# A change to a kernel

A Trainium2 kernel in raw Bass. Each change is traced through the code before it is run; then its result is given, and at the end why.

## The inputs

From the reference program:

~~~python
kernel_name = 'mk_xattn_seq_d1_seqx_r2_03d48e'
~~~

The reference program's inputs, by name, type and shape:

~~~text
x: float32 [4, 1024, 1024]
ctx_2048: float32 [4, 1601, 1024]
mask_Bx1xSxS2_ff0: float32 [4, 1, 1024, 1601]
L0_xattn_Wq: float32 [1024, 1024]
L0_xattn_bq: float32 [1024]
L0_xattn_Wk: float32 [1024, 256]
L0_xattn_bk: float32 [256]
L0_xattn_Wv: float32 [1024, 256]
L0_xattn_bv: float32 [256]
L0_xattn_Wo: float32 [1024, 1024]
L0_xattn_bo: float32 [1024]
L0_xattn_gamma: float32 [1024]
L0_xattn_beta: float32 [1024]
~~~

## The kernel

This version passes the check below. Parts that the changes do not touch are left out, as marked.

~~~python
from contextlib import ExitStack
import numpy as np
import concourse.bass as bass
from concourse import mybir
F32 = mybir.dt.float32
F32R = mybir.dt.float32r
ALU = mybir.AluOpType
ACT = mybir.ActivationFunctionType
P = 128
B, L, H = 4, 1024, 1024
S = 1601
NH, KVH, HD = 32, 8, 32
G = NH // KVH
KV = KVH * HD
KT = H // P
SCALE = float(HD) ** -0.5
# ... lines 17 to 26 stand in the diff
ST = -(-S // P)
SLAST = S - (ST - 1) * P
STACK = 3 * HD
SHIFT = STACK + 3
OQ = 256
MT = B * L // P
FMAX = 3.0e38
FAR = 1.0e37
SPAD = 1604
HALVES = ((0, 400, 400), (800, 1202, 402))
def xattn_program(nc, x, ctx_kv, mask, wq, bq, wk, bk, wv, bv, wo, bo, gamma, beta, out):
    x_flat = x.rearrange("b l h -> (b l) h")
    ctx_flat = ctx_kv.rearrange("b s h -> (b s) h")
# ... lines 40 to 46 stand in the diff
    r_dram = nc.dram_tensor("reciprocals", [NSTEP, G, LQ], F32, kind="Internal").ap()
    with ExitStack() as whole:
        ident = whole.enter_context(nc.sbuf_tensor("ident", [P, P], F32))
        mask_sum = whole.enter_context(nc.sbuf_tensor("mask_sum", [P, MT], F32))
        project(nc, x_flat, ctx_flat, mask_flat, wq, bq, wk, bk, wv, bv, q_dram, k_dram, v_dram, ident, mask_sum)
# ... lines 52 to 57 stand in the diff
        def sem(name):
            return held.enter_context(nc.semaphore(name))
# ... lines 60 to 114 stand in the diff
        full = [sb(f"full{i}", [P, XC]) for i in range(2)]
# ... lines 116 to 125 stand in the diff
        sum_done = sem("sum_done")
        sum_read = sem("sum_read")
        part_hi = sem("part_hi")
# ... lines 129 to 339 stand in the diff
    NROW = G * LQ // P
    LEAD = 6
    LAG = 2
    POOL = (0, 1, 3, 4, 6, 7, 9, 10)
    REST = tuple(st for st in range(ST) if st not in POOL)
    RINGS = (4, 2)
    SUMS_AT = 2
    PACE = [(1, 1, 0, 1) if st == SUMS_AT or (st - LAG) % ST in REST else (1, 0, 1, 0) for st in range(ST)]
    assert sum(map(sum, PACE)) == 2 * NROW
    MIXED_AT, DENOM_AT = 2, 3
    TURN_AT = 10
    NPOOL = len(POOL) - 1
    QB = 4
    NLT = LQ // P
    NB = L // LQ
    def ring(st):
        return (POOL, RINGS[0], 0) if st in POOL else (REST, RINGS[1], RINGS[0])
    def buffer(s, st):
        tiles, size, first = ring(st)
        return first + (s * len(tiles) + tiles.index(st)) % size
    def tile_before(s, st):
        tiles, size, _ = ring(st)
        n = s * len(tiles) + tiles.index(st) - size
        return n // len(tiles), tiles[n % len(tiles)]
    with ExitStack() as held:
        def sb(name, shape, dt=F32):
            return held.enter_context(nc.sbuf_tensor(name, shape, dt))
        def sem(name):
            return held.enter_context(nc.semaphore(name))
        q_sb = [sb(f"q_sb{i}", [SHIFT, G, LQ], F32R) for i in range(QB)]
        k_sb = [sb(f"k_sb{i}", [SHIFT, SPAD], F32R) for i in range(QB)]
        v_sb = [sb(f"v_sb{i}", [P, ST, HD]) for i in range(QB)]
        mask_max = sb("mask_max", [P, NLT, SPAD])
        mask_exp = sb("mask_exp", [P, NLT, S])
# ... lines 374 to 377 left out
        parts = sb("parts", [P, 3, NROW], F32R)
# ... lines 379 to 386 left out
        score = [held.enter_context(nc.psum_tensor(f"score{i}", [P, 2, 512], F32)) for i in range(2)]
        logit = [held.enter_context(nc.psum_tensor(f"logit{i}", [P, LQ], F32)) for i in range(2)]
        mixed = held.enter_context(nc.psum_tensor("mixed", [P, LQ], F32))
# ... lines 390 to 394 left out
        mask_in = [sem(f"mask_in{i}") for i in range(NLT)]
# ... lines 396 to 406 left out
        turn_done = sem("turn_done2")
# ... lines 408 to 410 left out
        exp_done = sem("exp_done")
# ... lines 412 to 417 left out
        mixed_stored = [sem(f"mixed_stored{i}") for i in range(2)]
        denom_stored = [sem(f"denom_stored{i}") for i in range(2)]
        LOGITS0, MIX0, MAX0 = QB * ST * G, QB * ST, 2 * NROW
        block = held.enter_context(nc.Block())
        @block.sync
        def _(sp):
            sp.wait_ge(flag_done, 1)
            any_mask = sp.value_load(flag[0:1, 0:1], min_val=0, max_val=1)
            def load_step(b, lq, n):
                a, j = b * NB + lq, n % QB
                step = a * KVH + n
                sp.wait_ge(logit_done, step * (ST * G) + ST * G)
                sp.sem_inc(sync_seen, 1)
                for r, part in enumerate((0, 1, 0)):
# ... lines 432 to 438 stand in the diff
                cols = slice(n * HD, (n + 1) * HD)
                sp.dma_start(v_sb[j][:, 0:ST - 1, :], v_dram[bass.ds(b * S, (ST - 1) * P), cols].rearrange("(t p) d -> p t d", p=P)).then_inc(v_in[j], 16)
                sp.dma_start(v_sb[j][0:SLAST, ST - 1, :], v_dram[bass.ds(b * S + (ST - 1) * P, SLAST), cols]).then_inc(v_in[j], 16)
            def load_mask(a, lt):
                sp.wait_ge(max_done, a * (2 * NROW * KVH) + 2 * G * (lt + 1))
                sp.sem_inc(sync_seen, 1)
                sp.dma_start(mask_max[:, lt, 0:S], mask_flat[bass.ds(a * LQ + lt * P, P), :]).then_inc(mask_in[lt], 16)
            def mask_landed(a, lt):
                sp.wait_ge(mask_in[lt], a * 16 + 16)
                sp.sem_inc(mask_ready[lt], KVH // QUAD)
            def load_mask_exp(a):
                with sp.If(any_mask > 0):
                    sp.wait_ge(logit_done, a * (KVH * ST * G) + LOGITS0)
                    sp.sem_inc(sync_seen, 1)
                    for lt in range(NLT):
                        sp.dma_start(mask_exp[:, lt, :], mask_flat[bass.ds(a * LQ + lt * P, P), :]).then_inc(mask_exp_in, 16)
            def shift(step, j):
                sp.wait_ge(turn_copied, step + 1)
                sp.sem_inc(sync_seen, 1)
# ... lines 458 to 460 left out
            def store(step, par):
                sp.wait_ge(mixed_copied, step + 1)
                sp.sem_inc(sync_seen, 1)
                sp.dma_start(a_dram[bass.ds(step, 1)].rearrange("a p l -> (a p) l"), mixed_sb[par][:]).then_inc(mixed_stored[par], 16)
                sp.wait_ge(denom_copied, step + 1)
                sp.sem_inc(sync_seen, 1)
                sp.dma_start(d_dram[bass.ds(step, 1)].rearrange("a h l -> (a h) l"), denom_sb[par][0:P:HD, :]).then_inc(denom_stored[par], 16)
            def batch(b, first=False, last=False):
                for lq in range(NB):
                    for n in range(KVH):
                        a = b * NB + lq
                        step = a * KVH + n
# ... lines 473 to 481 left out
                        final = last and lq == NB - 1
# ... lines 483 to 510 left out
        def _(pool):
# ... lines 512 to 519 left out
            def add(quad, s, n):
                step, st = quad * QUAD + s, POOL[n + 1]
                pool.wait_ge(exp_done, quad * (QUAD * ST * G) + (s * ST + st + 1) * G)
                if n == 0:
                    pool.wait_ge(denom_done, step + 1)
                    first = weights[buffer(s, POOL[0])]
                else:
                    pool.wait_ge(pool_added, step * NPOOL + n)
                    first = sum_pool[s % 2]
                nc.gpsimd.tensor_tensor(sum_pool[s % 2][:], first[:], weights[buffer(s, st)][:], ALU.add).then_inc(pool_added, 1)
            pool.wait_ge(flag_done, 1)
            any_mask = pool.value_load(flag[0:1, 0:1], min_val=0, max_val=1)
            with pool.Fori(0, NLQ) as a:
                with pool.If(any_mask > 0):
                    pool.wait_ge(mask_exp_in, a * (16 * NLT) + 16 * NLT)
                    pool.sem_inc(mask_exp_seen, 1)
                    nc.gpsimd.tensor_scalar(mask_exp[:], mask_exp[:], -FAR, None, ALU.max).then_inc(mask_exp_ready, KVH // QUAD)
                for q in range(KVH // QUAD):
                    for s in range(QUAD):
                        for n in range(NPOOL):
                            add(a * (KVH // QUAD) + q, s, n)
        @block.tensor
        def _(pe):
            pe.sem_inc(logit_done, LOGITS0)
            pe.sem_inc(mix_done, MIX0)
            pe.sem_inc(denom_done, 2)
            pe.wait_ge(const_done, 2 + 2 * QB)
            pe.wait_ge(count_done, 1)
            nc.tensor.matmul(denom[0:1, 0:1], count[:], ones[:, 0:1], start=True, stop=True).then_inc(total_done, 1)
            def scores(quad, m, j):
                buf, k = m // NROW % QB, m % NROW
                lt, h = k // G, k % G
                if k == 0 and j == 0:
                    pe.wait_ge(qk_in[buf], quad * 96 + 96 * (m // (NROW * QUAD) + 1))
                if not (isinstance(quad, int) and quad * QUAD * NROW + m == 0):
                    pe.wait_ge(max_done, quad * (2 * QUAD * NROW) + (2 * m + j - 1 + MAX0))
                s0, s1, w = HALVES[j]
                for c, start in enumerate((s0, s1)):
                    last = nc.tensor.matmul(score[j][:, c, 0:w], q_sb[buf][0:STACK, h, lt * P:(lt + 1) * P], k_sb[buf][0:STACK, start:start + w], start=True, stop=True)
                last.then_inc(score_done, 1)
            def turn(quad, s):
# ... lines 561 to 567 stand in the diff
                n = (s * ST + st) * G + h
                if st == 0 and h == 0:
                    pe.wait_ge(shift_in[s], quad * 48 + 48)
                    if masked:
                        pe.wait_ge(mask_exp_ready, quad + 1)
                if not (isinstance(quad, int) and quad == 0 and n < 2):
                    pe.wait_ge(exp_done, quad * (QUAD * ST * G) + (n - 1))
                if st == TURN_AT + 1 and h == 0:
                    step = quad * QUAD + s
                    pe.wait_ge(turn_copied, NSTEP if isinstance(step, int) and step == NSTEP - 1 else step + 2)
                w = min(P, S - st * P)
                keys = slice(st * P, st * P + w)
                bank = logit[h % 2]
                if masked:
                    for lt in range(NLT):
                        nc.tensor.matmul(bank[0:w, lt * P:(lt + 1) * P], mask_exp[:, lt, keys], ident[:], start=(lt == 0), stop=False, skip_group_check=True)
                nc.tensor.matmul(bank[0:w, :], k_sb[s][:, keys], q_sb[s][:, h, :], start=not masked, stop=True, skip_group_check=masked).then_inc(logit_done, 1)
            def sum_heads(out, lhs, rhs, w, start, stop, a=0, b=LQ):
                for h in range(G):
                    last = nc.tensor.matmul(out[h * HD:(h + 1) * HD, a:b], lhs, rhs[0:w, h, a:b], start=start, stop=stop, skip_group_check=b - a < LQ)
                return last
            def mix(quad, tile, a=0, b=LQ):
                s, st = tile // ST % QUAD, tile % ST
                if a == 0:
                    if st == 0:
                        pe.wait_ge(v_in[s], quad * 32 + 32)
                        if not (isinstance(quad, int) and quad * QUAD + s == 0):
                            pe.wait_ge(mixed_copied, quad * QUAD + s)
                    pe.wait_ge(exp_done, quad * (QUAD * ST * G) + (tile + 1) * G)
                w = min(P, S - st * P)
                last = sum_heads(mixed, v_sb[s][0:w, st, :], weights[buffer(s, st)], w, st == 0 and a == 0, st == ST - 1, a, b)
                if b == LQ:
                    last.then_inc(mix_done, 1)
            def total(quad, tile):
                s, st = tile // ST % QUAD, tile % ST
                if st == REST[0] and not (isinstance(quad, int) and quad * QUAD + s == 0):
                    pe.wait_ge(denom_copied, quad * QUAD + s)
                pe.wait_ge(exp_done, quad * (QUAD * ST * G) + (tile + 1) * G)
                w = min(P, S - st * P)
                sum_heads(denom, ones[0:w, :], weights[buffer(s, st)], w, st == REST[0], False)
            def denominators(step, par):
                pe.wait_ge(pool_added, step * NPOOL + NPOOL)
                sum_heads(denom, ones[:], sum_pool[par], P, False, True).then_inc(denom_done, 1)
# ... lines 611 to 656 left out
        def _(dve):
# ... lines 658 to 662 left out
            def maxima(quad, m, j):
# ... lines 664 to 672 left out
                s0, _, w = HALVES[j]
                half, whole = half_max[:, m % 2:m % 2 + 1], row_max[m // NROW % 2][:, h, lt:lt + 1]
# ... lines 675 to 708 left out
        def _(act):
# ... lines 710 to 712 left out
            def exponents(quad, s, st, h):
                n = (s * ST + st) * G + h
                before, old = tile_before(s, st)
# ... lines 716 to 754 left out
def output(nc, x_flat, wo, bo, gamma, beta, a_dram, d_dram, r_dram, out_flat):
    NT = OQ // P
    NOB = B * L // OQ
    with ExitStack() as held:
        def sb(name, shape, dt=F32):
            return held.enter_context(nc.sbuf_tensor(name, shape, dt))
        def sem(name):
            return held.enter_context(nc.semaphore(name))
# ... lines 763 to 776 left out
        acc = [held.enter_context(nc.psum_tensor(f"acc{i}", [P, 2, 512], F32)) for i in range(NT)]
        w_in, rows_in = sem("wo_in"), sem("rows_const_in")
        w_hi_done, w_lo_done = sem("wo_hi_done"), sem("wo_lo_done")
# ... lines 780 to 793 left out
        final = sem("final")
        stored = sem("out_stored")
        free = [sem(f"total_free{i}") for i in range(NT)]
        block = held.enter_context(nc.Block())
        @block.sync
        def _(sp):
            sp.dma_start(dens[:], d_dram.rearrange("a h l -> (a h l)").rearrange("(p n) -> p n", p=P)).then_inc(dens_in, 16)
            sp.dma_start(wo_raw[:], wo.rearrange("(t p) n -> p t n", p=P)).then_inc(w_in, 16)
            for row, src in ((bo_row, bo), (gamma_row, gamma), (beta_row, beta)):
                sp.dma_start(row[:], src.partition_broadcast(P)).then_inc(rows_in, 16)
            sp.wait_ge(dens_recip, 1)
            sp.dma_start(r_dram.rearrange("a h l -> (a h l)").rearrange("(p n) -> p n", p=P), dens[:]).then_inc(dens_out, 16)
            sp.wait_ge(dens_out, 16)
            def load_block(i, j):
                sp.wait_ge(a_lo_done, i * 2 + (j + 1))
                cols = slice(j * OQ, (j + 1) * OQ)
                sp.dma_start(a_in[j][:], a_dram[bass.ds(i * KVH, KVH), :, cols].rearrange("k p l -> p k l")).then_inc(a_landed[j], 16)
                for h in range(G):
                    sp.dma_start(r_in[j][h * HD:(h + 1) * HD], r_dram[bass.ds(i * KVH, KVH), h, cols].partition_broadcast(HD)).then_inc(a_landed[j], 16)
            def load_x(i, j):
                for t in range(NT):
                    sp.wait_ge(total_done, i * (2 * NT) + (j * NT + t + 1))
                    sp.dma_start(resid[t][:], x_flat[bass.ds(i * (2 * OQ) + (j * OQ + t * P), P), :]).then_inc(x_landed[t], 16)
            for j in range(2):
                load_block(0, j)
            with sp.Fori(0, NOB // 2 - 1) as i:
                for j in range(2):
                    load_x(i, j)
                    load_block(i + 1, j)
            for j in range(2):
                load_x(NOB // 2 - 1, j)
        @block.tensor
        def _(pe):
            pe.sem_inc(proj_done, 2 * NT)
            pe.wait_ge(w_lo_done, KVH)
            with pe.Fori(0, NOB // 2) as i:
                for j in range(2):
                    pe.wait_ge(a_lo_done, i * 2 + (j + 3))
                    for t in range(NT):
                        pe.wait_ge(total_done, i * (2 * NT) + (j * NT + t + 1))
                        cols = slice(t * P, (t + 1) * P)
                        for n in range(2):
                            out_cols = slice(n * 512, (n + 1) * 512)
                            terms = [(a, w, k) for a, w in ((a_hi[j], wo_hi), (a_lo[j], wo_hi), (a_hi[j], wo_lo)) for k in range(KVH)]
                            for m, (a, w, k) in enumerate(terms):
                                last = nc.tensor.matmul(acc[t][:, n, :], a[:, k, cols], w[:, k, out_cols], start=(m == 0), stop=(m == len(terms) - 1))
                        last.then_inc(proj_done, 1)
        @block.scalar
        def _(act):
            act.wait_ge(w_in, 16)
            for k in range(KVH):
                nc.scalar.copy(wo_hi[:, k, :], wo_raw[:, k, :]).then_inc(w_hi_done, 1)
            act.wait_ge(eps_done, 1)
            def split_hi(pair, j):
                act.wait_ge(normed_done, pair * 2 + (j + 1))
                act.wait_ge(proj_done, (pair * 2 + j) * NT + NT)
                nc.scalar.copy(a_hi[j][:], a_in[j][:]).then_inc(a_hi_done, 1)
            def deviations(pair, j):
                for t in range(NT):
                    act.wait_ge(chain, ((pair * 2 + j) * NT + (t + 1)) * 3)
                    nc.scalar.activation(spread[t][:, 0:1], moments[t][:, 1:2], ACT.Sqrt, bias=eps[:]).then_inc(std_done, 1)
            split_hi(0, 0)
            with act.Fori(0, NOB // 2 - 1) as i:
                split_hi(i, 1)
                deviations(i, 0)
                split_hi(i + 1, 0)
                deviations(i, 1)
            split_hi(NOB // 2 - 1, 1)
            deviations(NOB // 2 - 1, 0)
            deviations(NOB // 2 - 1, 1)
# ... lines 864 to 875 left out
            def split_lo(i, j):
                dve.wait_ge(a_hi_done, i * 2 + (j + 1))
                nc.vector.tensor_tensor(a_lo[j][:], a_in[j][:], a_hi[j][:].bitcast(F32), ALU.subtract).then_inc(a_lo_done, 1)
# ... lines 879 to 911 left out
        def _(pool):
            nc.gpsimd.memset(eps[:], EPS).then_inc(eps_done, 1)
            for t in range(NT):
                pool.sem_inc(free[t], 1)
            pool.wait_ge(rows_in, 48)
            def add_bias(i, j, t):
                pool.wait_ge(x_landed[t], i * 32 + (j * 16 + 16))
                nc.gpsimd.tensor_tensor(resid[t][:], resid[t][:], bo_row[:], ALU.add).then_inc(resid_done, 1)
            with pool.Fori(0, NOB // 2) as i:
                for j in range(2):
                    for t in range(NT):
                        add_bias(i, j, t)
                    for t in range(NT):
                        n = i * (2 * NT) + (j * NT + t)
                        pool.wait_ge(scaled, n * 2 + 2)
                        nc.gpsimd.tensor_tensor(total[t][:], total[t][:], beta_row[:], ALU.add).then_inc(final, 1)
                        pool.wait_ge(final, n + 1)
                        pool.dma_start(out_flat[bass.ds(i * (2 * OQ) + (j * OQ + t * P), P), :], total[t][:]).then_inc(stored, 16)
                        pool.wait_ge(stored, n * 16 + 16)
                        pool.sem_inc(free[t], 1)
# ... lines 932 to 945 left out
~~~

## The check

Each version is built for the chip and then run in the instruction-level simulator with its race detector on. The run must end, and the outputs must be finite and agree with the reference within bounds. A version can fail by a data race, a semaphore race, a deadlock, NaN or inf, wrong values, a read of memory that it has not written, or a refusal by the build. The simulator fills memory that was never written with NaN and refuses most reads of bytes that still belong to an earlier tile.

## Change 1, to the kernel above

~~~diff
--- before.py
+++ after.py
@@ -17,10 +17,7 @@
 EPS = 1e-6
 XC = 512
 NXC = B * L // XC
-CC = 402
-CSTART = (0, 400, 800, S - CC)
-NCC = len(CSTART)
-VSUB = (0, 128, 256, CC - P)
+NCC = -(-B * S // XC)
 LQ = 512
 NLQ = B * L // LQ
 NSTEP = NLQ * KVH
@@ -40,7 +37,7 @@
     mask_flat = mask.rearrange("b o l s -> (b o l) s")
     out_flat = out.rearrange("b l h -> (b l) h")
     q_dram = nc.dram_tensor("q_parts", [NLQ, KVH, 2, P, LQ], F32, kind="Internal").ap()
-    k_dram = nc.dram_tensor("k_parts", [B, 2, KV, S], F32, kind="Internal").ap()
+    k_dram = nc.dram_tensor("k_parts", [2, KV, B * S], F32, kind="Internal").ap()
     v_dram = nc.dram_tensor("v_rows", [B * S, KV], F32, kind="Internal").ap()
     a_dram = nc.dram_tensor("weighted", [NSTEP, P, LQ], F32, kind="Internal").ap()
     d_dram = nc.dram_tensor("denominators", [NSTEP, G, LQ], F32, kind="Internal").ap()
@@ -52,6 +49,34 @@
         attend(nc, mask_flat, q_dram, k_dram, v_dram, a_dram, d_dram, ident, mask_sum)
         output(nc, x_flat, wo, bo, gamma, beta, a_dram, d_dram, r_dram, out_flat)
 def project(nc, x_flat, ctx_flat, mask_flat, wq, bq, wk, bk, wv, bv, q_dram, k_dram, v_dram, ident, mask_sum):
+    XG, KG = KT, KV // P
+    CG = KG + XC // P
+    BESIDE = {"x": [(t,) for t in range(KT)], "ctx": [(0, 1), (2, 3), (4,), (5,), (6,), (7,)]}
+    HALF = H // 2
+    MPC = MT // NXC
+    def chunk(kind, c):
+        return c if kind == "ctx" else c + NCC
+    def sums(kind, c):
+        return c * CG if kind == "ctx" else c * XG + NCC * CG
+    def parts(kind, c):
+        return c * KG if kind == "ctx" else c * XG + NCC * KG
+    def start(c):
+        return B * S - XC if isinstance(c, int) and c == NCC - 1 else c * XC
+    def bank(kind, par, g):
+        return ((par * CG if kind == "ctx" else NCC * CG) + g) % 4
+    def final(kind, c):
+        return kind == "x" and isinstance(c, int) and c == NXC - 1
+    def all_chunks(engine, step):
+        with engine.Fori(0, NCC // 2 - 1) as i:
+            for par in range(2):
+                step("ctx", i * 2 + par, par)
+        for c in range(NCC - 3, NCC):
+            step("ctx", c, c % 2)
+        with engine.Fori(0, NXC // 2 - 1) as i:
+            for par in range(2):
+                step("x", i * 2 + par, (par + NCC) % 2)
+        for c in range(NXC - 2, NXC):
+            step("x", c, (c + NCC) % 2)
     with ExitStack() as held:
         def sb(name, shape, dt=F32):
             return held.enter_context(nc.sbuf_tensor(name, shape, dt))
@@ -60,55 +85,9 @@
         wq_hi, wq_lo = sb("wq_hi", [P, KT, H], F32R), sb("wq_lo", [P, KT, H], F32R)
         wk_hi, wk_lo = sb("wk_hi", [P, KT, KV], F32R), sb("wk_lo", [P, KT, KV], F32R)
         wv_hi, wv_lo = sb("wv_hi", [P, KT, KV], F32R), sb("wv_lo", [P, KT, KV], F32R)
-        bq_col, bk_col = sb("bq_col", [P, KT]), sb("bk_col", [P, KV // P])
+        bq_col, bk_col = sb("bq_col", [P, KT]), sb("bk_col", [P, KG])
         bq_scaled = sb("bq_scaled", [P, KT])
         bv_row = sb("bv_row", [P, KV])
-        with ExitStack() as staging:
-            w_raw = staging.enter_context(nc.sbuf_tensor("w_raw", [P, KT, H], F32))
-            kv_raw = staging.enter_context(nc.sbuf_tensor("kv_raw", [P, 2, KT, KV], F32))
-            wq_in, wk_in, wv_in, bias_in = (staging.enter_context(nc.semaphore(n)) for n in ("wq_in", "wk_in", "wv_in", "bias_in"))
-            w_hi_done, w_lo_done = (staging.enter_context(nc.semaphore(n)) for n in ("w_hi_done", "w_lo_done"))
-            ident_zero, ident_done = (staging.enter_context(nc.semaphore(n)) for n in ("ident_zero", "ident_done"))
-            parts = (
-                (wq_in, w_raw[:], wq_hi, wq_lo),
-                (wk_in, kv_raw[:, 0], wk_hi, wk_lo),
-                (wv_in, kv_raw[:, 1], wv_hi, wv_lo),
-            )
-            block = staging.enter_context(nc.Block())
-            @block.sync
-            def _(sp):
-                sp.dma_start(w_raw[:], wq.rearrange("(t p) n -> p t n", p=P)).then_inc(wq_in, 16)
-                sp.dma_start(kv_raw[:, 0], wk.rearrange("(t p) n -> p t n", p=P)).then_inc(wk_in, 16)
-                sp.dma_start(kv_raw[:, 1], wv.rearrange("(t p) n -> p t n", p=P)).then_inc(wv_in, 16)
-                with nc.allow_non_contiguous_dma(reason="biases by column"):
-                    sp.dma_start(bq_col[:], bq.rearrange("(c p) -> p c", p=P)).then_inc(bias_in, 16)
-                    sp.dma_start(bk_col[:], bk.rearrange("(c p) -> p c", p=P)).then_inc(bias_in, 16)
-                sp.dma_start(bv_row[:], bv.partition_broadcast(P)).then_inc(bias_in, 16)
-            @block.scalar
-            def _(act):
-                for raw_in, raw, hi, _ in parts:
-                    act.wait_ge(raw_in, 16)
-                    for t in range(KT):
-                        nc.scalar.copy(hi[:, t, :], raw[:, t, :]).then_inc(w_hi_done, 1)
-            @block.vector
-            def _(dve):
-                n = 0
-                for _, raw, hi, lo in parts:
-                    for t in range(KT):
-                        n += 1
-                        dve.wait_ge(w_hi_done, n)
-                        nc.vector.tensor_tensor(lo[:, t, :], raw[:, t, :], hi[:, t, :].bitcast(F32), ALU.subtract).then_inc(w_lo_done, 1)
-                dve.wait_ge(bias_in, 48)
-                nc.vector.tensor_scalar(bq_scaled[:], bq_col[:], SCALE, None, ALU.mult).then_inc(w_lo_done, 1)
-                dve.wait_ge(w_lo_done, 3 * KT + 1)
-            @block.gpsimd
-            def _(pool):
-                nc.gpsimd.memset(ident[:], 0.0).then_inc(ident_zero, 1)
-                pool.wait_ge(ident_zero, 1)
-                nc.gpsimd.affine_select(out=ident[:], in_=ident[:], compare_op=ALU.not_equal, fill=1.0, base=0,
-                                        pattern=[[-1, P]], channel_multiplier=1).then_inc(ident_done, 1)
-                pool.wait_ge(ident_done, 1)
-        MPC = MT // (B * NCC)
         rows = sb("rows", [P, XC // P, H])
         t_hi = [sb(f"t_hi{i}", [P, KT, XC], F32R) for i in range(2)]
         t_lo = [sb(f"t_lo{i}", [P, KT, XC], F32R) for i in range(2)]
@@ -116,10 +95,21 @@
         o_hi = [sb(f"o_hi{i}", [P, XC], F32R) for i in range(2)]
         o_lo = [sb(f"o_lo{i}", [P, XC], F32R) for i in range(2)]
         v_out = [sb(f"v_out{i}", [P, KV]) for i in range(2)]
-        mask_tile = [sb(f"mask_tile{i}", [P, S]) for i in range(MPC)]
+        landing = sb("landing", [P, 2 * S])
+        LAND = 2 * S // H
         turned = [held.enter_context(nc.psum_tensor(f"turned{i}", [P, XC], F32)) for i in range(2)]
         summed = [held.enter_context(nc.psum_tensor(f"summed{i}", [P, XC], F32)) for i in range(4)]
-        rows_in = sem("rows_in")
+        w_pieces = [(w.rearrange("(t p) n -> p t n", p=P)[:, t:t + n], hi[:, t:t + n, :], lo[:, t:t + n, :])
+                    for w, hi, lo, n in ((wk, wk_hi, wk_lo, H // KV), (wv, wv_hi, wv_lo, H // KV), (wq, wq_hi, wq_lo, 1))
+                    for t in range(0, KT, n)]
+        KVW = 2 * KT * KV // H
+        W_RUNS = (range(KVW), range(KVW, KVW + 3), range(KVW + 3, KVW + 6), range(KVW + 6, len(w_pieces)))
+        w_in = [sem(f"w_in{i}") for i in range(LAND)]
+        w_hi_done, w_lo_done = sem("w_hi_done"), sem("w_lo_done")
+        bias_in = sem("bias_in")
+        bias_done = sem("bias_done")
+        ident_zero, ident_done = sem("ident_zero"), sem("ident_done")
+        rows_in = [sem(f"rows_in{i}") for i in range(2)]
         turn_done = sem("turn_done")
         hi_done = sem("hi_done")
         lo_done = sem("lo_done")
@@ -129,211 +119,217 @@
         part_lo = sem("part_lo")
         part_stored = sem("part_stored")
         v_stored = sem("v_stored")
-        mask_in = sem("mask_tile_in")
+        mask_in = [sem(f"mask_tile_in{i}") for i in range(2)]
         mask_summed = sem("mask_summed")
         mask_seen = sem("mask_seen")
         part_free = [sem(f"part_free{i}") for i in range(2)]
         v_free = [sem(f"v_free{i}") for i in range(2)]
-        XG, CG = KT, KV // P + len(VSUB)
-        NX_SLICE, NX_SUM, NX_PART = NXC * KT, NXC * XG, NXC * XG // 2
-        def slices(kind, c):
-            return c * KT if kind == "x" else c * KT + NX_SLICE
-        def sums(kind, c):
-            return c * XG if kind == "x" else c * CG + NX_SUM
-        def landed(kind, c):
-            return c * 16 + 16 if kind == "x" else c * 32 + (16 * NXC + 32)
-        def width(kind):
-            return XC if kind == "x" else CC
         block = held.enter_context(nc.Block())
         @block.sync
         def _(sp):
-            def load_x(c):
-                sp.dma_start(rows[:], x_flat[bass.ds(c * XC, XC), :].rearrange("(t p) h -> p t h", p=P)).then_inc(rows_in, 16)
-            load_x(0)
-            with sp.Fori(1, NXC) as c:
-                sp.wait_ge(turn_done, c * KT)
-                load_x(c)
-            with sp.Fori(0, B) as b:
-                for n, start in enumerate(CSTART):
-                    sp.wait_ge(turn_done, b * (NCC * KT) + (NX_SLICE + n * KT))
-                    sp.dma_start(rows[:, 0:3, :], ctx_flat[bass.ds(b * S + start, 3 * P), :].rearrange("(t p) h -> p t h", p=P)).then_inc(rows_in, 16)
-                    sp.dma_start(rows[0:CC - 3 * P, 3, :], ctx_flat[bass.ds(b * S + (start + 3 * P), CC - 3 * P), :]).then_inc(rows_in, 16)
+            def load(kind, c, half):
+                u = chunk(kind, c)
+                if not (isinstance(u, int) and u == 0):
+                    sp.wait_ge(turn_done, u * KT + (half - 1) * KT // 2)
+                src, first = (ctx_flat, start(c)) if kind == "ctx" else (x_flat, c * XC)
+                cols = slice(half * HALF, (half + 1) * HALF)
+                sp.dma_start(rows[:, :, cols], src[bass.ds(first, XC), cols].rearrange("(t p) h -> p t h", p=P)).then_inc(rows_in[half], 16)
+            def load_mask(c, j):
+                tile = c * MPC + j
+                sp.wait_ge(mask_summed, tile + 1)
+                sp.dma_start(landing[:, j % 2 * S:(j % 2 + 1) * S], mask_flat[bass.ds(tile * P, P), :]).then_inc(mask_in[j % 2], 16)
+            def step(kind, c, par):
+                turns = kind == "ctx" and isinstance(c, int) and c == NCC - 1
+                following = ("x", 0) if turns else (kind, c + 1)
+                for half in range(2):
+                    if not final(kind, c):
+                        load(*following, half)
+                if kind == "x":
+                    for j in range(MPC):
+                        load_mask(c, j)
+                if turns:
+                    sp.wait_ge(w_lo_done, len(w_pieces))
+            for half in range(2):
+                load("ctx", 0, half)
+            with nc.allow_non_contiguous_dma(reason="biases by column"):
+                sp.dma_start(bq_col[:], bq.rearrange("(c p) -> p c", p=P)).then_inc(bias_in, 16)
+                sp.dma_start(bk_col[:], bk.rearrange("(c p) -> p c", p=P)).then_inc(bias_in, 16)
+            sp.dma_start(bv_row[:], bv.partition_broadcast(P)).then_inc(bias_in, 16)
+            all_chunks(sp, step)
         @block.tensor
         def _(pe):
-            pe.sem_inc(sum_done, 2 * XG)
-            def turn(kind, c):
-                n0 = slices(kind, c)
-                pe.wait_ge(rows_in, landed(kind, c))
-                for t in range(KT):
-                    pe.wait_ge(lo_done, n0 + (t + 1))
-                    for at in range(0, width(kind), P):
-                        w = min(P, width(kind) - at)
-                        last = nc.tensor.transpose(turned[t % 2][:, at:at + w], rows[0:w, at // P, t * P:(t + 1) * P], ident[0:w, 0:w])
-                    last.then_inc(turn_done, 1)
+            pe.sem_inc(sum_done, 1)
+            pe.wait_ge(ident_done, 1)
+            def turn(u, t):
+                if t % (KT // 2) == 0:
+                    pe.wait_ge(rows_in[t // (KT // 2)], u * 16 + 16)
+                pe.wait_ge(lo_done, u * KT + (t + 1))
+                for a in range(XC // P):
+                    last = nc.tensor.transpose(turned[t % 2][:, a * P:(a + 1) * P], rows[:, a, t * P:(t + 1) * P], ident[:])
+                last.then_inc(turn_done, 1)
             def three(acc, pairs):
-                n = 0
-                for lhs, rhs in pairs:
+                for n, (lhs, rhs) in enumerate(pairs):
                     last = nc.tensor.matmul(acc, lhs, rhs, start=(n == 0), stop=(n == len(pairs) - 1))
-                    n += 1
                 last.then_inc(sum_done, 1)
-            def multiply(kind, c, par):
-                n0, g = sums(kind, c), 0
-                off = 0 if kind == "x" else par * CG
-                pe.wait_ge(lo_done, slices(kind, c) + (KT + 2))
+            def step(kind, c, par):
+                u = chunk(kind, c)
                 hi, lo = t_hi[par], t_lo[par]
-                w_hi, w_lo, tiles = (wq_hi, wq_lo, KT) if kind == "x" else (wk_hi, wk_lo, KV // P)
-                for ct in range(tiles):
-                    pe.wait_ge(sum_read, n0 + (g + 1))
-                    cols = slice(ct * P, (ct + 1) * P)
-                    three(summed[(off + g) % 4][:, 0:width(kind)],
-                          [(w[:, t, cols], m[:, t, 0:width(kind)]) for w, m in ((w_hi, hi), (w_hi, lo), (w_lo, hi)) for t in range(KT)])
-                    g += 1
-                if kind == "ctx":
-                    for v0 in VSUB:
-                        pe.wait_ge(sum_read, n0 + (g + 1))
-                        three(summed[(off + g) % 4][:, 0:KV],
-                              [(m[:, t, v0:v0 + P], w[:, t, :]) for m, w in ((hi, wv_hi), (lo, wv_hi), (hi, wv_lo)) for t in range(KT)])
-                        g += 1
-            turn("x", 0)
+                for g, beside in enumerate(BESIDE[kind]):
+                    if not final(kind, c):
+                        for t in beside:
+                            turn(u + 1, t)
+                    if g == 0:
+                        pe.wait_ge(lo_done, u * KT + (KT + 2))
+                    pe.wait_ge(sum_read, sums(kind, c) + (g + 1))
+                    acc = summed[bank(kind, par, g)]
+                    if kind == "x" or g < KG:
+                        w_hi, w_lo = (wq_hi, wq_lo) if kind == "x" else (wk_hi, wk_lo)
+                        cols = slice(g * P, (g + 1) * P)
+                        three(acc[:], [(w[:, t, cols], m[:, t, :]) for w, m in ((w_hi, hi), (w_hi, lo), (w_lo, hi)) for t in range(KT)])
+                    else:
+                        cols = slice((g - KG) * P, (g - KG + 1) * P)
+                        three(acc[:, 0:KV], [(m[:, t, cols], w[:, t, :]) for m, w in ((hi, wv_hi), (lo, wv_hi), (hi, wv_lo)) for t in range(KT)])
+            for t in range(KT):
+                turn(0, t)
+            pe.wait_ge(w_lo_done, KVW)
+            with pe.Fori(0, NCC // 2 - 1) as i:
+                for par in range(2):
+                    step("ctx", i * 2 + par, par)
+            for c in range(NCC - 3, NCC):
+                step("ctx", c, c % 2)
+            pe.wait_ge(w_lo_done, len(w_pieces))
             with pe.Fori(0, NXC // 2 - 1) as i:
                 for par in range(2):
-                    turn("x", i * 2 + (par + 1))
-                    multiply("x", i * 2 + par, par)
-            turn("x", NXC - 1)
-            multiply("x", NXC - 2, 0)
-            turn("ctx", 0)
-            multiply("x", NXC - 1, 1)
-            with pe.Fori(0, B * NCC // 2 - 1) as i:
-                for par in range(2):
-                    turn("ctx", i * 2 + (par + 1))
-                    multiply("ctx", i * 2 + par, par)
-            turn("ctx", B * NCC - 1)
-            multiply("ctx", B * NCC - 2, 0)
-            multiply("ctx", B * NCC - 1, 1)
+                    step("x", i * 2 + par, (par + NCC) % 2)
+            for c in range(NXC - 2, NXC):
+                step("x", c, (c + NCC) % 2)
         @block.scalar
         def _(act):
-            def split_hi(kind, c, par):
-                n0 = slices(kind, c)
-                before = c * XG + XG if kind == "x" else (c + 9) * XG if isinstance(c, int) and c < 2 else c * CG + (NX_SUM + 2 * XG - CG)
-                act.wait_ge(sum_done, before)
-                for t in range(KT):
-                    act.wait_ge(turn_done, n0 + (t + 1))
-                    nc.scalar.copy(t_hi[par][:, t, 0:width(kind)], turned[t % 2][:, 0:width(kind)]).then_inc(hi_done, 1)
-            def parts_hi(kind, c, par):
-                n0 = sums(kind, c) + 2 * XG
-                off = 0 if kind == "x" else par * CG
-                if kind == "ctx":
-                    if not (isinstance(c, int) and c == 0):
-                        act.wait_ge(mask_summed, c * MPC)
-                    for j in range(MPC):
-                        act.dma_start(mask_tile[j][:], mask_flat[bass.ds(c * (MPC * P) + j * P, P), :]).then_inc(mask_in, 16)
-                for g in range(KT if kind == "x" else KV // P):
-                    act.wait_ge(sum_done, n0 + (g + 1))
-                    seq = c * (XG // 2) + g // 2 if kind == "x" else c + NX_PART
-                    act.wait_ge(part_free[g % 2], seq + 1)
-                    acc = summed[(off + g) % 4][:, 0:width(kind)]
-                    if kind == "x":
-                        ins = nc.scalar.activation(o_hi[g % 2][:, 0:XC], acc, ACT.Identity, bias=bq_scaled[:, g:g + 1], scale=SCALE)
-                    else:
-                        ins = nc.scalar.activation(o_hi[g % 2][:, 0:CC], acc, ACT.Identity, bias=bk_col[:, g:g + 1])
-                    ins.then_inc(part_hi, 1)
-            split_hi("x", 0, 0)
-            with act.Fori(0, NXC // 2 - 1) as i:
-                for par in range(2):
-                    split_hi("x", i * 2 + (par + 1), 1 - par)
-                    parts_hi("x", i * 2 + par, par)
-            split_hi("x", NXC - 1, 1)
-            parts_hi("x", NXC - 2, 0)
-            split_hi("ctx", 0, 0)
-            parts_hi("x", NXC - 1, 1)
-            split_hi("ctx", 1, 1)
-            parts_hi("ctx", 0, 0)
-            with act.Fori(0, B * NCC // 2 - 1) as i:
-                split_hi("ctx", i * 2 + 2, 0)
-                parts_hi("ctx", i * 2 + 1, 1)
-                split_hi("ctx", i * 2 + 3, 1)
-                parts_hi("ctx", i * 2 + 2, 0)
-            parts_hi("ctx", B * NCC - 1, 1)
+            def landed(n):
+                hi = w_pieces[n][1]
+                return landing[:, n % LAND * H:(n % LAND + 1) * H].rearrange("p (t n) -> p t n", t=hi.shape[1])
+            def load_weights(pieces):
+                for n in pieces:
+                    if n >= LAND:
+                        act.wait_ge(w_lo_done, n - LAND + 1)
+                    act.dma_start(landed(n), w_pieces[n][0]).then_inc(w_in[n % LAND], 16)
+            def split_weights_hi(pieces):
+                for n in pieces:
+                    act.wait_ge(w_in[n % LAND], n // LAND * 16 + 16)
+                    nc.scalar.copy(w_pieces[n][1], landed(n)).then_inc(w_hi_done, 1)
+            load_weights(range(LAND))
+            def split_hi(u, t, par):
+                act.wait_ge(turn_done, u * KT + (t + 1))
+                nc.scalar.copy(t_hi[par][:, t, :], turned[t % 2][:]).then_inc(hi_done, 1)
+            def step(kind, c, par):
+                u, n0 = chunk(kind, c), sums(kind, c)
+                act.wait_ge(sum_done, n0 + 1)
+                for g, beside in enumerate(BESIDE[kind]):
+                    if not final(kind, c):
+                        for t in beside:
+                            split_hi(u + 1, t, 1 - par)
+                    if kind == "ctx" and isinstance(c, int) and g == 2:
+                        split_weights_hi(W_RUNS[c - NCC + 4])
+                    if kind == "x" or g < KG:
+                        act.wait_ge(sum_done, n0 + (g + 2))
+                        act.wait_ge(part_free[g % 2], c + 1 if kind == "ctx" else c * (XG // 2) + (NCC + g // 2 + 1))
+                        acc = summed[bank(kind, par, g)][:]
+                        if kind == "x":
+                            ins = nc.scalar.activation(o_hi[g % 2][:], acc, ACT.Identity, bias=bq_scaled[:, g:g + 1], scale=SCALE)
+                        else:
+                            ins = nc.scalar.activation(o_hi[g % 2][:], acc, ACT.Identity, bias=bk_col[:, g:g + 1])
+                        ins.then_inc(part_hi, 1)
+                if kind == "ctx" and isinstance(c, int) and c < NCC - 1:
+                    load_weights(W_RUNS[c - NCC + 5])
+            for t in range(KT):
+                split_hi(0, t, 0)
+            split_weights_hi(range(KVW - LAND))
+            load_weights(range(LAND, KVW))
+            split_weights_hi(range(KVW - LAND, KVW))
+            load_weights(W_RUNS[1])
+            act.wait_ge(bias_in, 48)
+            act.wait_ge(bias_done, 1)
+            all_chunks(act, step)
         @block.vector
         def _(dve):
             dve.sem_inc(lo_done, 2)
             dve.sem_inc(sum_read, 4)
-            def split_lo(kind, c, par):
-                n0 = slices(kind, c)
-                for t in range(KT):
-                    dve.wait_ge(hi_done, n0 + (t + 1))
-                    w = width(kind)
-                    nc.vector.tensor_tensor(t_lo[par][:, t, 0:w], turned[t % 2][:, 0:w], t_hi[par][:, t, 0:w].bitcast(F32), ALU.subtract).then_inc(lo_done, 1)
-            def parts_lo(kind, c, par):
-                n0 = sums(kind, c)
-                p0 = c * XG if kind == "x" else c * (KV // P) + NXC * XG
-                off = 0 if kind == "x" else par * CG
-                w, tiles = (XC, KT) if kind == "x" else (CC, KV // P)
-                for g in range(tiles):
-                    dve.wait_ge(part_hi, p0 + (g + 1))
-                    acc = summed[(off + g) % 4][:, 0:w]
-                    if kind == "x":
-                        ins = nc.vector.tensor_scalar(full[g % 2][:, 0:w], acc, SCALE, bq_scaled[:, g:g + 1], ALU.mult, ALU.add)
+            dve.sem_inc(mask_summed, 2)
+            def split_lo(u, t, par):
+                dve.wait_ge(hi_done, u * KT + (t + 1))
+                nc.vector.tensor_tensor(t_lo[par][:, t, :], turned[t % 2][:], t_hi[par][:, t, :].bitcast(F32), ALU.subtract).then_inc(lo_done, 1)
+            def split_weights_lo(pieces):
+                for n in pieces:
+                    _, hi, lo = w_pieces[n]
+                    dve.wait_ge(w_hi_done, n + 1)
+                    raw = landing[:, n % LAND * H:(n % LAND + 1) * H].rearrange("p (t n) -> p t n", t=hi.shape[1])
+                    nc.vector.tensor_tensor(lo, raw, hi.bitcast(F32), ALU.subtract).then_inc(w_lo_done, 1)
+            def sum_mask(c, j):
+                dve.wait_ge(mask_in[j % 2], c * (8 * MPC) + (j // 2 + 1) * 16)
+                dve.sem_inc(mask_seen, 1)
+                nc.vector.tensor_reduce(mask_sum[:, bass.ds(c * MPC + j, 1)], landing[:, j % 2 * S:(j % 2 + 1) * S], mybir.AxisListType.X, ALU.add,
+                                        apply_absolute_value=True).then_inc(mask_summed, 1)
+            def step(kind, c, par):
+                u, n0 = chunk(kind, c), sums(kind, c)
+                for g, beside in enumerate(BESIDE[kind]):
+                    if not final(kind, c):
+                        for t in beside:
+                            split_lo(u + 1, t, 1 - par)
+                    if kind == "ctx" and isinstance(c, int) and g == 2:
+                        split_weights_lo(W_RUNS[c - NCC + 4])
+                    acc = summed[bank(kind, par, g)]
+                    if kind == "x" or g < KG:
+                        dve.wait_ge(part_hi, parts(kind, c) + (g + 1))
+                        if kind == "x":
+                            ins = nc.vector.tensor_scalar(full[g % 2][:], acc[:], SCALE, bq_scaled[:, g:g + 1], ALU.mult, ALU.add)
+                        else:
+                            ins = nc.vector.tensor_scalar(full[g % 2][:], acc[:], bk_col[:, g:g + 1], None, ALU.add)
+                        ins.then_inc(sum_read, 1)
+                        dve.wait_ge(sum_read, n0 + (g + 5))
+                        nc.vector.tensor_tensor(o_lo[g % 2][:], full[g % 2][:], o_hi[g % 2][:].bitcast(F32), ALU.subtract).then_inc(part_lo, 1)
                     else:
-                        ins = nc.vector.tensor_scalar(full[g % 2][:, 0:w], acc, bk_col[:, g:g + 1], None, ALU.add)
-                    ins.then_inc(sum_read, 1)
-                    dve.wait_ge(sum_read, n0 + (g + 5))
-                    nc.vector.tensor_tensor(o_lo[g % 2][:, 0:w], full[g % 2][:, 0:w], o_hi[g % 2][:, 0:w].bitcast(F32), ALU.subtract).then_inc(part_lo, 1)
-                if kind == "ctx":
-                    for j in range(len(VSUB)):
-                        g = tiles + j
-                        dve.wait_ge(sum_done, n0 + (g + 1 + 2 * XG))
-                        dve.wait_ge(v_free[j % 2], c * 2 + (j // 2 + 1))
-                        nc.vector.tensor_tensor(v_out[j % 2][:], summed[(off + g) % 4][:, 0:KV], bv_row[:], ALU.add).then_inc(sum_read, 1)
-                    dve.wait_ge(mask_in, c * (16 * MPC) + 16 * MPC)
-                    dve.sem_inc(mask_seen, MPC)
-                    for j in range(MPC):
-                        nc.vector.tensor_reduce(mask_sum[:, bass.ds(c * MPC + j, 1)], mask_tile[j][:], mybir.AxisListType.X, ALU.add, apply_absolute_value=True).then_inc(mask_summed, 1)
-            split_lo("x", 0, 0)
-            with dve.Fori(0, NXC // 2 - 1) as i:
-                for par in range(2):
-                    split_lo("x", i * 2 + (par + 1), 1 - par)
-                    parts_lo("x", i * 2 + par, par)
-            split_lo("x", NXC - 1, 1)
-            parts_lo("x", NXC - 2, 0)
-            split_lo("ctx", 0, 0)
-            parts_lo("x", NXC - 1, 1)
-            with dve.Fori(0, B * NCC // 2 - 1) as i:
-                for par in range(2):
-                    split_lo("ctx", i * 2 + (par + 1), 1 - par)
-                    parts_lo("ctx", i * 2 + par, par)
-            split_lo("ctx", B * NCC - 1, 1)
-            parts_lo("ctx", B * NCC - 2, 0)
-            parts_lo("ctx", B * NCC - 1, 1)
-            dve.wait_ge(mask_summed, MT)
+                        j = g - KG
+                        dve.wait_ge(sum_done, n0 + (g + 2))
+                        dve.wait_ge(v_free[j % 2], c * (XC // P // 2) + (j // 2 + 1))
+                        nc.vector.tensor_tensor(v_out[j % 2][:], acc[:, 0:KV], bv_row[:], ALU.add).then_inc(sum_read, 1)
+                    if kind == "x" and g % 2:
+                        sum_mask(c, g // 2)
+            for t in range(KT):
+                split_lo(0, t, 0)
+            split_weights_lo(W_RUNS[0])
+            dve.wait_ge(bias_in, 48)
+            nc.vector.tensor_scalar(bq_scaled[:], bq_col[:], SCALE, None, ALU.mult).then_inc(bias_done, 1)
+            dve.wait_ge(bias_done, 1)
+            all_chunks(dve, step)
+            dve.wait_ge(mask_summed, 2 + MT)
         @block.gpsimd
         def _(pool):
+            nc.gpsimd.memset(ident[:], 0.0).then_inc(ident_zero, 1)
+            pool.wait_ge(ident_zero, 1)
+            nc.gpsimd.affine_select(out=ident[:], in_=ident[:], compare_op=ALU.not_equal, fill=1.0, base=0,
+                                    pattern=[[-1, P]], channel_multiplier=1).then_inc(ident_done, 1)
             for i in range(2):
                 pool.sem_inc(part_free[i], 1)
                 pool.sem_inc(v_free[i], 1)
-            with pool.Fori(0, NXC) as c:
-                for g in range(KT):
-                    pool.wait_ge(part_lo, c * XG + (g + 1))
+            def step(kind, c, par):
+                p0 = parts(kind, c)
+                for g in range(XG if kind == "x" else KG):
+                    pool.wait_ge(part_lo, p0 + (g + 1))
                     for n, part in enumerate((o_hi, o_lo)):
-                        dst = q_dram[bass.ds(c, 1), g, n].rearrange("a p l -> (a p) l")
+                        if kind == "x":
+                            dst = q_dram[bass.ds(c, 1), g, n].rearrange("a p l -> (a p) l")
+                        else:
+                            dst = k_dram[n, g * P:(g + 1) * P, bass.ds(start(c), XC)]
                         pool.dma_start(dst, part[g % 2][:].bitcast(F32)).then_inc(part_stored, 16)
-                    pool.wait_ge(part_stored, c * (32 * XG) + 32 * (g + 1))
+                    pool.wait_ge(part_stored, p0 * 32 + 32 * (g + 1))
                     pool.sem_inc(part_free[g % 2], 1)
-            with pool.Fori(0, B) as b:
-                for n, start in enumerate(CSTART):
-                    for g in range(KV // P):
-                        seq = NXC * XG + n * (KV // P) + g + 1
-                        pool.wait_ge(part_lo, b * (NCC * KV // P) + seq)
-                        for m, part in enumerate((o_hi, o_lo)):
-                            dst = k_dram[bass.ds(b, 1), m, g * P:(g + 1) * P, start:start + CC].rearrange("b p s -> (b p) s")
-                            pool.dma_start(dst, part[g % 2][:, 0:CC].bitcast(F32)).then_inc(part_stored, 16)
-                        pool.wait_ge(part_stored, b * (32 * NCC * KV // P) + 32 * seq)
-                        pool.sem_inc(part_free[g % 2], 1)
-                    for j, v0 in enumerate(VSUB):
-                        pool.wait_ge(sum_read, b * (NCC * CG) + (NX_SUM + n * CG + KV // P + j + 1 + 4))
-                        pool.dma_start(v_dram[bass.ds(b * S + (start + v0), P), :], v_out[j % 2][:]).then_inc(v_stored, 16)
-                        pool.wait_ge(v_stored, b * (16 * NCC * len(VSUB)) + 16 * (n * len(VSUB) + j + 1))
+                if kind == "ctx":
+                    for j in range(XC // P):
+                        pool.wait_ge(sum_read, sums(kind, c) + (KG + j + 1 + 4))
+                        pool.dma_start(v_dram[bass.ds(start(c) + j * P, P), :], v_out[j % 2][:]).then_inc(v_stored, 16)
+                        pool.wait_ge(v_stored, c * (16 * XC // P) + 16 * (j + 1))
                         pool.sem_inc(v_free[j % 2], 1)
+            all_chunks(pool, step)
 def attend(nc, mask_flat, q_dram, k_dram, v_dram, a_dram, d_dram, ident, mask_sum):
     QUAD = 4
     NQUAD = NSTEP // QUAD
@@ -432,7 +428,7 @@
                     src = q_dram[bass.ds(a, 1), n, part].rearrange("a (h d) l -> (a d) h l", d=HD)
                     sp.dma_start(q_sb[j][r * HD:(r + 1) * HD].bitcast(F32), src).then_inc(qk_in[j], 16)
                 for r, part in enumerate((0, 0, 1)):
-                    src = k_dram[bass.ds(b, 1), part, n * HD:(n + 1) * HD, :].rearrange("b d s -> (b d) s")
+                    src = k_dram[part, n * HD:(n + 1) * HD, bass.ds(b * S, S)]
                     sp.dma_start(k_sb[j][r * HD:(r + 1) * HD, 0:S].bitcast(F32), src).then_inc(qk_in[j], 16)
                 sp.wait_ge(mix_done, step * ST + ST)
                 sp.sem_inc(sync_seen, 1)
@@ -561,7 +557,7 @@
                 step = quad * QUAD + s
                 pe.wait_ge(rest_done, step * 4 + 4)
                 if not (isinstance(step, int) and step == 0):
-                    pe.wait_ge(exp_done, quad * (QUAD * ST * G) + ((s - 1) * ST + TURN_AT + 1) * G)
+                    pe.wait_ge(exp_done, quad * (QUAD * ST * G) + (((s - 1) * ST + TURN_AT) * G + 3))
                 pe.sem_inc(parts_seen, 1)
                 nc.tensor.transpose(logit[0][0:3 * NROW, 0:P], parts[:].bitcast(F32).rearrange("p a r -> p (a r)"), ident[:]).then_inc(turn_done, 1)
             def logits(quad, s, st, h, masked):
~~~

### Trace

1. Hunks in order.
 - Constants: `CC`, `CSTART`, `VSUB` go; `NCC = -(-B*S//XC)` = ceil(6404/512) = 13.
 - `k_dram` becomes `[2, KV, B*S]`.
 - New helpers in `project`: `chunk`, `sums`, `parts`, `start`, `bank`, `final`, `all_chunks`. Context chunks now come before x chunks.
 - The separate weight block goes. `landing [P, 2*S]` replaces `w_raw`, `kv_raw` and `mask_tile`; `w_in[3]`, `rows_in[2]`, `mask_in[2]`, `bias_done` appear.
 - All five engine programs of `project` are rewritten (`turned`, `summed`, `t_hi/lo`, `o_hi/lo`, `v_out`).
 - `attend`: k loads re-indexed; the `exp_done` threshold before `turn` falls by one.

2. Sizes. KG=2, CG=6, XG=8, MPC=32/8=4, LAND=3202//1024=3. SBUF bytes per partition: wq parts 65536, wk and wv parts 32768, `rows` 16384, `t_hi/t_lo` 65536, `full/o_hi/o_lo` 12288, `v_out` 2048, `landing` 12808, `bv_row` 1024, `ident` 512, `mask_sum` 128, bias columns 72. The sum is 209104. The Trainium skill's SBUF page gives about 208 KiB usable, leaving about 3,700 bytes. The removed mask tiles were 2 x 6404 = 12808, so the resident total does not grow. PSUM uses 2+4 = 6 banks of 8.

3. Chunk coverage. `all_chunks` visits c = 0..9 in five trips, then 10, 11, 12; x visits 0..5, then 6, 7. Chunk 12 starts at 6404-512 = 5892 and overlaps chunk 11 (5632..6143). Could two DRAM writes race? Pool waits `part_stored, p0*32 + 32*(g+1)` after both stores and `v_stored, c*64 + 16*(j+1)` after each v store, so chunk 11's writes have landed before chunk 12's are issued. The rewritten rows hold the same projections. Parity: context 12 has par 0, x 0 has (0+13)%2 = 1, so the alternation continues.

4. `rows`. A load of chunk u waits `turn_done >= u*8 + (half-1)*KT//2`: half 0 gives 8u-4, half 1 gives 8u. For u=1 half 0, four turns of chunk 0 (columns 0..511) are finished; for half 1 all eight. PE waits `rows_in[t//4] >= u*16+16`. At u=13 this is 224: thirteen context loads and x 0, one load in flight per semaphore. The last needed load is u=20, issued in x step 6; `final` stops both load and turn in step 7.

5. `turned`. `lo_done` starts at 2; turn(u,t) waits 8u+t+1, hence 8u+t-1 real subtractions, covering the use two turns earlier. ACT's read precedes DVE's through `hi_done`. Does the split of chunk u+1 overwrite `t_hi[1-par]` while PE still reads chunk u-1? ACT first waits `sum_done >= n0+1`; with the initial 1 this means all n0 sums of earlier chunks have completed. DVE's `t_lo` write follows `hi_done`, so it inherits that order.

6. `summed`. Sum index is 6c+g, or 78+8c+g for x. Banks: context par 1 gives (6+g)%4, matching 6c mod 4 = 2 for odd c; x gives (78+g)%4, and 8c is a multiple of 4. PE waits `sum_read >= index+1` with initial 4, so index-3 reads are finished, including the one of index-4. ACT and the v path wait index+2 on `sum_done` (initial 1), which is this sum itself. DVE reads a K or x bank only after `part_hi`, hence not beside ACT. The boundary trip is context 12, g=5 (index 77, bank 1), then x 0, g=0 (index 78, bank 2).

7. Output buffers. `part_free` for context needs c+1 with one use per parity per chunk. For x it needs 4c+13+g//2+1: at c=0, g=0 that is 14 = 1+13 releases; at c=7, g=7 it is 45 = 1+13+31. `v_free` needs 2c+j//2+1, two uses per chunk. Pool's `sum_read` wait is n0+2+j+1+4, exactly the count after that `v_out` write. DVE's self-wait n0+g+5 equals 4+n0+g+1, so the read of `full` follows its completion.

8. Weights. Pieces: wk 2, wv 2, wq 8, total 12, each 1024 floats; runs 0..3, 4..6, 7..9, 10..11. Piece 3 loads slot 0 after `w_lo_done >= 1`, and ACT has itself waited piece 0's DMA. Piece 11: slot 2, `w_in` threshold 3*16+16 = 64, matched by pieces 2, 5, 8, 11. PE waits 4 before context (wk and wv whole) and 12 before x. Is every run loaded before its split? Run 1 is loaded before the steps and split at c=10; run 2 after step 10, split at 11; run 3 after step 11, split at 12. Inside the loop c is an expression, so the `isinstance` branches stay out. It closes. The views `[P,4,256]` and `[P,1,1024]` match source and destination.

9. Biases and identity. `bias_in` is awaited at the full 48; ACT also waits `bias_done`, and DVE waits its own `bias_done` before reading `bq_scaled`. The vector page warns that same-engine read-after-write needs such a wait, and it is there. PE waits `ident_done` before the first transpose.

10. Masks in `landing`. SP waits `w_lo_done >= 12` before x steps; each low subtraction follows its high copy, so both readers have finished. Tile k waits `mask_summed >= k+1` with initial 2, hence tile k-2 is summed. `mask_in` thresholds are 32c+16 and 32c+32, right for two loads per half per chunk. Sums occur at g=1,3,5,7. The end count 34 is 2+32.

11. Is there a cycle? PE at context g=1 turns t=2,3, needing low parts 0 and 1, which DVE does before awaiting sum 0's `part_hi`. At g=2, t=4 needs low part 2, after DVE's g=0 result, whose sum PE has issued. At g=5, t=7 needs low part 5, done in DVE's g=3, after only sum 2. In x step c, SP loads rows c+1 before blocking on masks; mask 3 needs DVE's g=3, which needs rows c+1 at most. The SP wait for 12 pieces needs DVE at c=12, g=2, which uses x 0 rows already issued. No cycle closes.

12. `k_dram`. The writer uses `[n, g*P:(g+1)*P, start..+512]`, the reader `[part, n*HD.., b*S..+1601]`; the last read ends at 3*1601+1601 = 6404. Layout, order of dimensions and bounds agree.

13. `turn` in `attend`. The old threshold was (tile 10 + 1)*4, the new one 10*4+3 of the previous step. Does the transpose overwrite unread logits? It writes `logit[0]`, used by even heads; head 2 is the third exponent of tile 10. Head 3 lies in `logit[1]`, a different bank. The old threshold shows tile 10's logits precede the call, and tile 11, h=0 waits `turn_copied` step+2. The call lines and `exponents` body are partly left out; the printed `n-1` wait establishes the same unoffset counting. A transpose clears bits only in its own bank, and the PSUM page allows concurrent access to different banks.

14. Weighing. No fault was found. The riskiest new access is the transpose into `logit[0]` while head 3's exponent may still run; `bank = logit[h % 2]` separates them. Next is the reuse of `landing`, closed by `sp.wait_ge(w_lo_done, len(w_pieces))`. The forecast is that the changed version passes; the remaining risk lies in left-out lines of `attend`.

Verdict before the run: it passes the check (chance of passing: 87 in 100).

### Result

The version passed the check.

## Why change 1 passed

A near version deadlocked:

~~~text
DeadlockException: Deadlock detected!
simulate(): machine quiescent with 7 timeline(s) still parked — deadlock:
  Core 0: PE waits for SP, SP waits for DVE, DVE waits for ACT, ACT waits for PE.
  The program has branches, so an instruction said to be still to come may never run.
  Core 0: PE is stuck at I-23765 (FusedRegOps, just before kernel.py:168): rows_in0 (Sem109) is 224 and must be >= 240. SP I-173 (DMACopy, kernel.py:136) would add 16, but comes 4 instructions after I-23744, where SP is stuck; 2 more instructions would add to it.
[cut]
~~~

From that version to this one:

~~~diff
--- before.py
+++ after.py
@@ -143,9 +143,9 @@
                 following = ("x", 0) if turns else (kind, c + 1)
                 for half in range(2):
-                    if kind == "x":
-                        for j in ((0, 1, 2), (3,))[half]:
-                            load_mask(c, j)
                     if not final(kind, c):
                         load(*following, half)
+                if kind == "x":
+                    for j in range(MPC):
+                        load_mask(c, j)
                 if turns:
                     sp.wait_ge(w_lo_done, len(w_pieces))
~~~

In x step c, SP issues both halves of chunk c+1's rows before any mask load, through `load(*following, half)`. That order is what could most easily have broken.

`load_mask(c, 2)` waits `mask_summed >= 4c+3`. With the initial 2, this means mask 4c must be summed, which DVE does only at g=1. DVE's g=0 and g=1 first run `split_lo` on chunk c+1, which needs ACT's copies, PE's turns and those rows. Mask 3 needs DVE's g=3, whose splits t=0..3 need only the first half of those rows. The row loads themselves wait only on turns of the chunk before, so no cycle closes.

The near version put masks 0, 1 and 2 ahead of row half 0. In x step 0, SP blocked on `mask_summed >= 3` with x 1's first half unissued: the initial 2 meets the waits of masks 0 and 1, and mask 2's is the only unmet SP wait on DVE before that load. The message fits: `rows_in0` is 224 (13 context loads plus x 0) and must be 240, which is 14*16+16 for chunk 14. Its chain, PE for SP, SP for DVE, DVE for ACT, ACT for PE, is this cycle.

The deciding rule comes from the code: a queue stops at an unmet wait, so a load behind it is never issued.

The trace in hindsight. The forecast was right. Step 11 decided it: "SP loads rows c+1 before blocking on masks" names exactly the order that the near version lacked. Step 4's 224 at u=13 is the value at which PE then stuck. 

Step 13 rests partly on left-out lines: where `turn` is called and the body of `exponents`. The pass settles that doubt for the simulator only. The fit in about 208 KiB (step 2) and the absence of a cycle or reported race in `project` are likewise borne out by the build and the simulated run; a run on the chip is not run.

To carry over. When one in-order queue issues both prefetches and loads that wait for a consumer, check that no such wait stands before a prefetch that the consumer needs, directly or through other engines, to reach the awaited increment.
